# A change to a kernel

A Trainium2 kernel in Tile. Each change is traced through the code before it is run; then its result is given, and at the end why.

## The inputs

The reference program's inputs, by name, type and shape:

~~~text
x: float32 [4096, 256]
adj: float32 [4096, 4096]
L0_gnn_W: float32 [256, 256]
L0_gnn_a: float32 [128, 4]
L0_gnn_bias: float32 [1, 256]
L0_gnn_res_w: float32 [256, 256]
L0_gnn_res_b: float32 [256]
L1_gnn_W1: float32 [64, 256]
L1_gnn_W2: float32 [64, 64]
L1_gnn_W3: float32 [64, 256]
L1_gnn_U1: float32 [2, 256, 256]
L1_gnn_U2: float32 [2, 256, 256]
L1_gnn_ln_g: float32 [256]
L1_gnn_ln_b: float32 [256]
~~~

## The kernel

This version passes the check below. Parts that the changes do not touch are left out, as marked.

~~~python
from contextlib import ExitStack
import concourse.bass as bass
import concourse.tile as tile
from concourse import mybir
from concourse.masks import make_identity
from concourse._compat import with_exitstack
F32 = mybir.dt.float32
I32 = mybir.dt.int32
I16 = mybir.dt.int16
U8 = mybir.dt.uint8
BF16 = mybir.dt.bfloat16
F16 = mybir.dt.float16
# ... lines 13 to 23 left out
DA = 64
# ... lines 25 to 82 left out
):
    nc = tc.nc
    N = x.shape[0]
    NT = N // P
# ... lines 87 to 89 left out
    dram = ctx.enter_context(tc.tile_pool(name="dram", bufs=1, space=DRAM))
# ... lines 91 to 94 left out
    feats = ctx.enter_context(tc.tile_pool(name="feats", bufs=1))
    def room(name, dtype=F32):
        return feats.tile([P, NT, D + 2], dtype, tag="xf", name=name)
    xf = room("xf")[:, :, : D + 1]
# ... lines 99 to 101 left out
    def keys(name, dtype=F32R):
        return const.tile([P, N], dtype, tag="kT", name=name)
    landing, kT = keys("landing", F32), []
# ... lines 105 to 120 left out
    graph_attention(
        tc, x, xT, adjT, W, a, bias, res_w, res_b, ident, eps, w3, landing,
        lambda: kT.append(keys("kT")) or kT[0], xf, x1_d, src_d, mask_d, adj_d, narrow, load_weights,
# ... lines 124 to 130 left out
    with tc.If(missed != 0):
        xf = room("xf_again")[:, :, : D + 1]
        landing = keys("landing_again", F32)
# ... lines 134 to 143 left out
def graph_attention(
    ctx, tc, x, xT, adjT, W, a, bias, res_w, res_b, ident, eps, w3, landing, keys, xf, x1_d, src_d,
    mask_d, adj_d, narrow, load_more,
):
    nc = tc.nc
    N = x.shape[0]
    NT = N // P
    NB = N // 512
    HN = N // 2
    HT = HN // P
    HB = HN // 512
# ... lines 155 to 157 left out
    one = ctx.enter_context(tc.tile_pool(name="g_one", bufs=1))
    two = ctx.enter_context(tc.tile_pool(name="g_two", bufs=2))
    ps_acc = ctx.enter_context(tc.tile_pool(name="g_acc", bufs=1, space=PSUM))
    ps = ctx.enter_context(tc.tile_pool(name="g_ps", bufs=5, space=PSUM))
    def shorten(b):
        rows, cols = slice(b * 512, (b + 1) * 512), slice(HN, N)
# ... lines 164 to 182 left out
        rows = slice((h % 2) * F, (h % 2 + 1) * F)
# ... lines 184 to 188 left out
    more = two.tile([P, 4, F], F32, tag="part", name="more").rearrange("p q f -> p (q f)")
# ... lines 190 to 214 left out
    top = one.tile([P, 1], F32, name="top")
# ... lines 216 to 222 left out
    def sources(half):
# ... lines 224 to 234 left out
        for k, slope in enumerate((1.0 - NEG_SLOPE, -NEG_SLOPE) if by_factors else (None,)):
            row = two.tile([P, 512], F32, tag="2k", name=f"row{half}_{k}", bufs=4)
            if by_factors:
                nc.scalar.activation(row, sp, AF.Exp, scale=slope)
            else:
                nc.scalar.copy(row, sp)
# ... lines 241 to 257 left out
    def project_evict(t):
        vp = made.pop(t)
        nc.scalar.copy(v[:, t].rearrange("p h f -> p (h f)"), vp[:, :D])
# ... lines 261 to 267 left out
        rp = ps.tile([P, 512], F32, tag="m", name=f"rp{t}")
# ... lines 269 to 279 left out
    def bounds():
        ext = two.tile([P, 4 * H], F32, tag="part", name="ext")
# ... lines 282 to 284 left out
        ext_all = two.tile([P, 4 * H], F32, tag="part", name="ext_all")
        nc.gpsimd.partition_all_reduce(ext_all, ext, P, bass.bass_isa.ReduceOp.max)
        e4 = ext_all.rearrange("p (s k h) -> p s k h", s=2, k=2)
        if by_factors:
# ... lines 289 to 294 left out
            nc.vector.tensor_reduce(top, bound, AX.X, ALU.max)
            nc.vector.tensor_scalar(narrow, top, 60.0, None, ALU.is_le)
        else:
# ... lines 298 to 300 left out
            nc.vector.tensor_reduce(top, tot, AX.XY, ALU.max)
            nc.vector.tensor_scalar(shift, top, -1.0, 60.0, ALU.mult, ALU.add)
            nc.vector.tensor_scalar(shift, shift, 0.0, None, ALU.min)
    class Flat:
# ... lines 305 to 319 left out
        def evict(self):
            nc.scalar.copy(flat_sums[:, 1, :], self.fp[:, H : 2 * H])
            for k in range(2):
                src = self.fp[k * F : (k + 1) * F, k:H:2]
                for half in range(2):
                    nc.scalar.copy(flat_sums[half * F : (half + 1) * F, 0, k:H:2], src)
    def normalise(t0):
        mv = two.tile([P, 4, 2], F32, tag="mv", name=f"mv{t0}")
        for q in range(4):
            st = two.tile([P, 6], F32, tag="st", name=f"st{t0}_{q}")
# ... lines 330 to 347 left out
    class Keys:
        def __init__(self, b):
            self.b = b
        def transpose(self):
            self.tp = []
            for c in range(2):
                tp = ps.tile([P, 512], F32, tag="m", name=f"tpk{self.b}_{c}")
# ... lines 355 to 360 left out
                self.tp.append(tp)
        def copy(self):
            self.xt = []
            for c, tp in enumerate(self.tp):
                t = two.tile([P, 512], F32, tag="2k", name=f"xk{self.b}_{c}", bufs=4)
                nc.scalar.copy(t, tp)
                self.xt.append(t)
        def product(self):
# ... lines 369 to 377 left out
        def evict(self):
            if not kept:
                kept.append(keys())
            self.part = kept[0][:, self.b * 512 : (self.b + 1) * 512]
            nc.scalar.copy(self.part, self.kp)
# ... lines 383 to 385 left out
    class Head:
        def __init__(self, half, h):
            self.half, self.h, self.id = half, h, f"{half}_{h}"
# ... lines 389 to 401 left out
        def evict(self, k):
            t = two.tile([P, 512], F32, tag="2k", name=f"oT{self.id}_{k}", bufs=4)
# ... lines 404 to 406 left out
            else:
                nc.scalar.copy(t, self.acc[k])
            self.oT[k] = t
        def transpose(self, k):
            op = ps.tile([P, 512], F32, tag="m", name=f"op{self.id}_{k}")
# ... lines 412 to 419 left out
        def add(self, b):
            part = self.op[b // 2][:, :, (b % 2) * F : (b % 2 + 1) * F]
            t = two.tile([P, 4, F], F32, tag="part", name=f"part{self.id}_{b}")
# ... lines 423 to 432 left out
    class Piece:
        def __init__(self, head, j):
            self.head, self.j, self.id = head, j, f"{head.id}_{j}"
# ... lines 436 to 440 left out
                self.adj = two.tile([P, HN], F32, tag="adj", name=f"adj{self.id}", bufs=3)
# ... lines 442 to 454 left out
        def shorten(self):
            b, other = divmod((self.head.h - 1) * NT + self.j, 3 * NT // NB)
# ... lines 457 to 475 left out
                self.other = two.tile([P, HN], F32, tag="adj", name=f"other{self.id}", bufs=3)
# ... lines 477 to 502 left out
        def product(self):
            head, ends = self.head, dict(start=self.j == 0, stop=self.j == NT - 1)
            if self.j == 0:
                head.acc = [
                    ps_acc.tile([P, 512], F32, tag=f"acc{k}", name=f"acc{head.id}_{k}")
                    for k in range(3)
                ]
            parts = [
# ... lines 511 to 514 left out
            for k, at, weights, b in parts:
                nc.tensor.matmul(
                    head.acc[k][at : at + 32, :],
                    weights,
# ... lines 519 to 523 left out
    plan = []
    def at(time, part, *args):
        plan.append((time, len(plan), part, args))
    def carry_out():
        for _, _, part, args in sorted(plan, key=lambda e: e[:2]):
            part(*args)
        plan.clear()
    time = 0
# ... lines 532 to 535 left out
    for t in range(NT):
# ... lines 537 to 539 left out
        late = 1.7 if by_factors else 0.02
        at(when + late, project_evict, t)
        at(when + late + 0.001, residual_evict, t)
    at(NT - 8 if by_factors else -17, sources, 1)
    at(NT + 20 if by_factors else -16, bounds)
    for head in heads:
        at(max(time - 12, -6), head.load)
        for j in range(NT):
# ... lines 548 to 560 left out
            at(time + 0.6, piece.product)
# ... lines 562 to 571 left out
        for b in range(HB):
            at(time + 4.9 + b, head.add, b)
            if head.h == H - 1:
# ... lines 575 to 577 left out
                if keys is None:
                    continue
                parts = Keys(head.half * HB + b)
                at(time + 8.5 + k, parts.transpose)
                at(time + 9.7 + k, parts.copy)
                at(time + 10.6 + k, parts.product)
                at(time + 11.8 + k, parts.evict)
                at(time + 12.3 + k, parts.evict_rest)
# ... lines 586 to 588 left out
    ):
        carry_out()
CHUNK = 128
TOP = 8
# ... lines 593 to 597 left out
ROUNDS = (3, 6)
# ... lines 599 to 604 left out
EASY = 28
# ... lines 606 to 611 left out
):
    nc = tc.nc
    N = out.shape[0]
    NT = N // P
    NB = N // 512
    NC = N // CHUNK
    JC = 4
    one = ctx.enter_context(tc.tile_pool(name="f_one", bufs=1))
    two = ctx.enter_context(tc.tile_pool(name="f_two", bufs=2))
    big = ctx.enter_context(tc.tile_pool(name="f_big", bufs=3))
    tiny = ctx.enter_context(tc.tile_pool(name="f_tiny", bufs=3))
    ps = ctx.enter_context(tc.tile_pool(name="f_tr", bufs=5, space=PSUM))
    ps_one = ctx.enter_context(tc.tile_pool(name="f_ps", bufs=1, space=PSUM))
    us = []
    for k, u in enumerate((U1T, U2T)):
# ... lines 627 to 629 left out
        us.append(t)
# ... lines 631 to 647 left out
    gains = [
        row(f"gains{n}", [down for _, down, _ in e] + [e[-1][2]]) for n, e in enumerate(EST)
    ]
    aims = [
        row(f"aims{n}", [aim for aim, _, _ in e] + list(SHARES) * n) for n, e in enumerate(EST)
    ]
    xa = one.tile([P, NT, D + 1], F32, name="xa")
    nc.gpsimd.memset(xa[:, :, D : D + 1], 1.0)
# ... lines 656 to 665 left out
    OWN = NT - EASY
# ... lines 667 to 676 left out
        part = w[:, free : free + length]
        free += length
        return part
    diags = [spare(FEW * P).rearrange("p (k c) -> p k c", k=FEW) for _ in range(2)]
    hx = spare(HARD * D).rearrange("p (b d) -> p b d", d=D)
    before = spare(P)
# ... lines 683 to 687 left out
    nc.gpsimd.affine_select(
        before, every, pattern=[[1, P]], compare_op=ALU.is_gt, fill=0.0, base=0, channel_multiplier=-1
# ... lines 690 to 693 left out
    is_hard = one.tile([P, EASY], F32, name="is_hard")
    nc.gpsimd.memset(is_hard, 0.0)
    BATCH = 7
    def counted(name, pattern, base, step=0):
        t = one.tile([P, pattern[0][1]], F32, name=name)
        nc.gpsimd.iota(
            t, pattern=pattern, base=base, channel_multiplier=step, allow_small_or_imprecise_dtypes=True
        )
        return t
    ids = counted("ids", [[P, EASY]], 1, 1)
    places = spare(P)
    nc.gpsimd.iota(
        places, pattern=[[1, P]], base=-ROOM, channel_multiplier=0, allow_small_or_imprecise_dtypes=True
# ... lines 707 to 715 left out
    def transposed(src, name):
# ... lines 717 to 719 left out
        def copy():
            t = two.tile([P, 2, P], F32, tag="xt", name=f"t_{name}", bufs=3)
            nc.scalar.copy(t.rearrange("p c i -> p (c i)"), tp[:, : 2 * P])
            return t
        return copy
    class Parts:
        def __init__(self, n, i, src):
            self.n, self.i, self.src = n, i, src
        def first(self):
            name = f"{self.n}_{self.i}"
# ... lines 730 to 739 left out
        rows = slice(i * P, (i + 1) * P)
        nc.scalar.dma_start(adj32_d[rows], adjT[rows])
    def load_parts(n):
        if n == 0:
            low.append(room("low", F32R))
# ... lines 745 to 747 left out
        for b in range(NB):
# ... lines 749 to 753 left out
    def keys(b):
        xt = []
        for c in range(2):
            tp = ps.tile([P, 512], F32, tag="tr", name=f"tpk{b}_{c}")
            for q in range(4):
                nc.tensor.transpose(
                    tp[:, q * P : (q + 1) * P], xa[:, b * 4 + q, c * P : (c + 1) * P], ident
                )
            t = two.tile([P, 512], F32, tag="at", name=f"xkt{b}_{c}", bufs=3)
            if c:
                nc.scalar.copy(t, tp)
            else:
                nc.vector.tensor_copy(t, tp)
            xt.append(t)
# ... lines 768 to 772 left out
        part = kT[:, b * 512 : (b + 1) * 512]
        nc.scalar.copy(part, kp)
        nc.vector.tensor_tensor(part[DA:], kp[DA:, :], part[DA:], ALU.subtract)
    class RowTile:
        def __init__(self, n, i, hard=None):
            self.n, self.i, self.hard = n, i, hard
            self.id = f"{n}_{i}" if hard is None else f"{n}_h{hard}"
            self.cur = xa if n else xf
            self.at = FIRST + i if n else i - EASY if hard is None else OWN + hard
            self.own = hx[:, hard, :] if hard is not None else self.cur[:, i, :]
# ... lines 783 to 785 left out
        def front_transpose(self):
            self.xt_copy = transposed(self.own, f"x{self.id}")
# ... lines 788 to 796 left out
        def front_q1_copy(self):
            qp = self.qp1
            self.q1 = two.tile([DA, P], F32, tag="q1", name=f"q1_{self.id}", bufs=1)
            nc.scalar.copy(self.q1, qp[:DA, :P])
        def front_q(self):
            qp = ps_one.tile([P, 512], F32, tag="misc", name=f"qq{self.id}")
            nc.tensor.matmul(
                qp[:, :P], w2.rearrange("p k a -> p (k a)"), self.q1, start=True, stop=True
            )
            self.qp = qp[:, :P]
        def front_q_copy(self):
            self.q = two.tile([P, 2, P], F32R, tag="q", name=f"q_{self.id}")
            nc.scalar.copy(self.q[:, 0], self.qp)
        def front_q_rest(self):
            nc.vector.tensor_tensor(self.q[:, 1], self.qp, self.q[:, 0], ALU.subtract)
        def logits(self, b):
# ... lines 813 to 819 left out
            lp = self.lps[b] = ps.tile([P, 512], F32, tag="tr", name=f"lp{self.id}_{b}")
# ... lines 821 to 824 left out
        def logits_evict(self, b):
            nc.scalar.copy(self.p[:, b * 512 : (b + 1) * 512], self.lps.pop(b))
        def tops(self, src, b):
# ... lines 828 to 832 left out
        def top(self):
# ... lines 834 to 858 left out
        def exp_cand(self):
# ... lines 860 to 979 left out
        def lift(self):
# ... lines 981 to 985 left out
        def final(self):
# ... lines 987 to 989 left out
        def sort(self, k):
# ... lines 991 to 997 left out
            best = self.s[:, k * TOP : (k + 1) * TOP]
            nc.vector.max(best, self.src)
            if k < rounds - 1:
                nc.vector.match_replace(self.rest_of, best, self.src, 0.0)
                self.src = self.rest_of
        def edge(self):
# ... lines 1004 to 1041 left out
        def select(self):
# ... lines 1043 to 1053 left out
        def product_transpose(self, b):
            if b == 0:
                self.a_t = {}
            tp = ps.tile([P, 512], F32, tag="tr", name=f"tpa{self.id}_{b}")
# ... lines 1058 to 1064 left out
        def product_copy(self, b):
            tp = self.a_t[b]
            at = two.tile([P, 512], F32, tag="at", name=f"at{self.id}_{b}", bufs=3)
            if self.n == 0 and b % 4 == 3:
                nc.vector.tensor_copy(at, tp)
            else:
                nc.scalar.copy(at, tp)
            self.a_t[b] = at
        def product(self, b):
# ... lines 1074 to 1085 left out
        def product_evict(self):
            self.ax = two.tile([P, D + 1], F32, tag="rows", name=f"ax{self.id}", bufs=3)
            nc.scalar.copy(self.ax, self.ap[:, : D + 1])
        def product_out(self):
# ... lines 1090 to 1097 left out
            elif self.hard is None:
                nc.scalar.activation(xa[:, self.i, :D], self.ax[:, :D], AF.Copy, scale=rs)
# ... lines 1100 to 1108 left out
    class EasyTile(RowTile):
        def __init__(self, i):
            self.n, self.i, self.id = 0, i, f"e{i}"
            self.own, self.hard = xf[:, i, :], None
            self.k = i % 2
        def logits(self, b):
# ... lines 1115 to 1117 left out
            lp = self.lps[b] = ps.tile([P, 512], F32, tag="tr", name=f"lp{self.id}_{b}")
# ... lines 1119 to 1122 left out
        def best(self):
# ... lines 1124 to 1128 left out
        def find(self):
# ... lines 1130 to 1136 left out
        def exps(self):
            self.pe = self.tiny("pe", FEW)
            nc.scalar.activation(self.pe, self.tv, AF.Exp, bias=self.ntop)
        def weights(self):
# ... lines 1141 to 1165 left out
        def gather(self, k):
# ... lines 1167 to 1182 left out
        def store(self):
            rows = two.tile([P, D + 1], F32, tag="rows", name=f"ax{self.id}", bufs=3)[:, :D]
            nc.scalar.activation(rows, self.ap[:, :D], AF.Copy, scale=self.rs)
            nc.sync.dma_start(xa1_d[self.i * P : (self.i + 1) * P, :], rows)
    class HardRows:
        def __init__(self, part):
            self.tiles = range(part * BATCH, (part + 1) * BATCH)
            self.cols = slice(part * BATCH, (part + 1) * BATCH)
            self.last = part == EASY // BATCH - 1
            self.id = part
        def count(self):
            self.cp = ps_one.tile([P, 512], F32, tag="misc", name=f"hp{self.id}")
            nc.tensor.matmul(self.cp[:, :EASY], before, is_hard, start=True, stop=True)
            nc.tensor.matmul(self.cp[:, 32 : 32 + EASY], every, is_hard, start=True, stop=True)
        def place(self):
# ... lines 1198 to 1200 left out
            upto, own = small("upto", EASY), self.cp[:, 32 : 32 + EASY]
            nc.vector.tensor_tensor_scan(
                upto, own, minus.to_broadcast([P, EASY]), 0.0, ALU.add, ALU.max
            )
            if self.last:
                nc.vector.tensor_scalar(fits, upto[:, EASY - 1 :], float(ROOM), None, ALU.is_le)
            u = small("at", BATCH)
            nc.vector.tensor_tensor(u, upto[:, self.cols], own[:, self.cols], ALU.subtract)
# ... lines 1209 to 1219 left out
            block = small("block", BATCH)
            nc.vector.tensor_reduce(block, passed, AX.X, ALU.add)
            nc.vector.scalar_tensor_tensor(u, block, -float(P), u, ALU.mult, ALU.add)
# ... lines 1223 to 1227 left out
            nc.vector.tensor_tensor(
                self.cells, tall(blocks, HARD), wide(block, HARD), ALU.is_equal
# ... lines 1230 to 1233 left out
        def enter(self):
# ... lines 1235 to 1258 left out
    def load_xa(b):
        nc.sync.dma_start(
            xa[:, b * 4 : (b + 1) * 4, :D],
            xa1_d[b * 512 : (b + 1) * 512, :].rearrange("(q p) d -> p q d", p=P),
        )
    class Mix:
        def __init__(self, n, i):
            self.n, self.i, self.id = n, i, f"{n}_{i}"
            self.adj, self.in_parts = {}, True
        def load(self, jc):
            cols = slice(self.i * P, (self.i + 1) * P)
            def rows_of(src, dtype, length, tag, bufs):
                js = slice(jc * JC * P, (jc * JC + length) * P)
                t = two.tile(
                    [P, length, P], dtype, tag=tag, name=f"{tag}{self.id}_{jc}", bufs=bufs
# ... lines 1274 to 1286 left out
        def times(self, adj, j, start=False, stop=False):
            if self.in_parts:
                parts = [low[0][:, j, :], high[:, j, :]]
            else:
                parts = [xf[:, j, :]]
            for k, (a, part) in enumerate(zip(adj, parts)):
                nc.tensor.matmul(
# ... lines 1294 to 1297 left out
                    stop=stop and k == len(parts) - 1,
                )
        def mix(self, jc):
            if jc == 0:
                self.rp = ps_one.tile([P, 512], F32, tag="rp", name=f"rp{self.id}")
            a = self.adj.pop(jc)
            for jj in range(JC):
                j = jc * JC + jj
                self.times([part[:, jj, :] for part in a], j, start=j == 0)
        def evict(self):
            self.times([ident_r, ident8] if self.in_parts else [ident], self.i, stop=True)
            self.fx = two.tile([P, D + 1], F32, tag="rows", name=f"fx{self.id}", bufs=3)
            nc.scalar.copy(self.fx, self.rp[:, : D + 1])
        def done(self):
            rr = tiny.tile([P, 1], F32, tag="rr", name=f"rr{self.id}")
            nc.vector.reciprocal(rr, self.fx[:, D : D + 1])
            rows = self.fx[:, :D]
            nc.scalar.activation(rows, rows, AF.Copy, scale=rr)
            if self.n < STEPS - 1:
                nc.sync.dma_start(xf1_d[self.i * P : (self.i + 1) * P, :], rows)
                self.parts = Parts(1, self.i, rows)
                self.parts.first()
        def done_parts(self):
            if self.n < STEPS - 1:
                self.parts.second()
        def out_load(self):
            rows = slice(self.i * P, (self.i + 1) * P)
            self.xa2 = two.tile([P, D], F32, tag="xa2", name=f"xa2b{self.id}", bufs=1)
            nc.sync.dma_start(self.xa2, xa2_d[rows, :])
        def out_load_f(self):
            rows = slice(self.i * P, (self.i + 1) * P)
            self.xa2 = None
            self.xf1 = two.tile([P, D], F32, tag="xf1", name=f"xf1b{self.id}", bufs=1)
            nc.sync.dma_start(self.xf1, xf1_d[rows, :])
        def out_load_x(self):
            rows = slice(self.i * P, (self.i + 1) * P)
            self.res = two.tile([P, D], F32, tag="res", name=f"res{self.id}", bufs=2)
            nc.sync.dma_start(self.res, x1_d[rows, :])
        def out_transpose(self, k):
            src = xa[:, self.i, :D] if k == 2 else (self.xf1, self.fx[:, :D], None, self.xa2)[k]
            self.ot_copy = transposed(src, f"o{k}{self.id}")
        def out_copy(self):
            self.ot = self.ot_copy()
        def out_product(self, k):
            if k == 0:
                self.zp = ps_one.tile([P, 512], F32, tag="misc", name=f"zp{self.id}")
            u = us[k // 2][:, k % 2]
            for c in range(2):
                nc.tensor.matmul(
                    self.zp[:, :D],
                    self.ot[:, c, :],
                    u[:, c, :],
                    start=k == 0 and c == 0,
                    stop=k == 3 and c == 1,
                )
        def stats(self, name):
            st = tiny.tile([P, 6], F32, tag="st", name=f"st{name}{self.id}")
            nc.vector.bn_stats(st, self.h)
            self.mv = tiny.tile([P, 2], F32, tag="mv", name=f"mv{name}{self.id}")
            nc.vector.bn_aggr(self.mv, st)
            self.rstd = rsqrt_by_exp(
                nc, nc.gpsimd, tiny, self.mv[:, 1:2], eps, f"{name}{self.id}"
            )
        def scale(self):
            r = self.rstd()
            less = tiny.tile([P, 1], F32, tag="u", name=f"less{self.id}")
            nc.gpsimd.tensor_scalar(less, self.mv[:, 0:1], r, -1.0, ALU.mult, ALU.mult)
            nc.scalar.activation(self.h, self.h, AF.Identity, scale=r, bias=less)
        def out_sum(self):
            self.h = two.tile([P, D], F32, tag="h", name=f"h{self.id}", bufs=2)
            nc.vector.tensor_tensor(self.h, self.zp[:, :D], self.res, ALU.add)
            self.stats("a")
        def out_norm(self):
            self.scale()
            h = self.h
            nc.gpsimd.tensor_tensor(h, h, gb[:, 0, :], ALU.mult)
            nc.gpsimd.tensor_tensor(self.res, self.res, gb[:, 1, :], ALU.add)
            nc.gpsimd.tensor_tensor(h, h, self.res, ALU.add)
        def out_stats(self):
            self.stats("b")
        def out_store(self):
            self.scale()
# ... lines 1380 to 1385 stand in the diff
        dict(
            tops=lambda k: [("logits_evict", k[1])],
            top=lambda k: each("tops", *range(8)),
            exp=lambda k: each("tops", *range(8)) + each("spread", *k),
            exp_cand=lambda k: ["top"],
            scalars=lambda k: each("spread", 0, 1) + each("exp", 0, 1),
            scalars2=lambda k: ["scalars", "exp_cand"],
            estimate=lambda k: ["scalars2"] if k[0] == 0 else each("move", k[0] - 1),
            final=lambda k: ["lift"],
            sort=lambda k: ["final"] if k[0] == 0 else each("sort", k[0] - 1),
            edge=lambda k: each("sort", ROUNDS[0] - 1),
            select=lambda k: ["edge"],
            product_transpose=lambda k: ["select"],
        ),
        dict(
            top=lambda k: each("logits_evict", *range(8)),
            exp=lambda k: each("spread", *k),
            scalars=lambda k: each("spread", 0, 1) + each("exp", 0, 1),
            scalars2=lambda k: ["scalars"],
            estimate=lambda k: ["scalars2"] if k[0] == 0 else each("move", k[0] - 1),
            final=lambda k: ["lift"],
            tops=lambda k: ["final"],
            sort=lambda k: each("tops", *range(8)) if k[0] == 0 else each("sort", k[0] - 1),
            edge=lambda k: each("sort", ROUNDS[1] - 1),
            inside=lambda k: ["edge"],
            cut=lambda k: ["inside"],
            product_transpose=lambda k: each("cut", *range(4)),
        ),
    )
    BOTH = dict(
        logits=lambda k: ["front_q_rest"],
        spread=lambda k: ["top"],
        product_evict=lambda k: each("product", *range(8)),
        product_out=lambda k: ["product_evict"],
        best=lambda k: each("logits_evict", *range(8)),
        find=lambda k: ["best"],
        mass_half=lambda k: ["best"],
        exps=lambda k: ["best"],
        weights=lambda k: ["exps"] + each("mass_half", 0, 1),
        gather=lambda k: ["find"],
        add=lambda k: each("gather", *range(FEW)) + ["weights"],
        store=lambda k: ["add"],
        mix=lambda k: each("load", *k),
        evict=lambda k: each("mix", *range(8)),
        done=lambda k: ["evict"],
        out_transpose=lambda k: (["out_load_f"], ["done"], [], ["out_load"])[k[0]],
        out_sum=lambda k: each("out_product", 3) + ["out_load_x"],
        out_norm=lambda k: ["out_sum"],
        out_stats=lambda k: ["out_norm"],
        out_store=lambda k: ["out_stats"],
    )
    def at(time, part, *args, does=None, needs=()):
        owner, name = getattr(part, "__self__", None), part.__name__
        mine = getattr(owner, "id", None)
        def key(entry):
            entry, k = (entry, ()) if isinstance(entry, str) else (entry[0], (entry[1],))
            return type(owner), mine, entry, k
        table = {**BOTH, **(NEEDS[owner.n] if isinstance(owner, RowTile) else {})}
        needs = list(needs)
# ... lines 1445 to 1457 stand in the diff
            for need in needs:
                assert need in done, (does, need)
            part(*args)
            done.update(does)
        plan.clear()
    def place_product(t, time, T):
        space = T["space"]
        for k in range(8):
            at(time + k * space, t.product_transpose, k)
            at(time + k * space + T["late"], t.product_copy, k)
            at(min(time + k * space + T["lag"], time + 8 * space - 0.001), t.product, k)
        at(time + 8 * space + 0.001, t.product_evict)
        at(time + 8 * space + T["out"], t.product_out, does=("rows", t.id))
    def place_queries(t, time, T):
        at(time + T["qt"], t.front_transpose, needs=[("own", t.id)] if t.hard is not None else ())
        at(time + T["qt"] + T["qlate"], t.front_copy)
        at(time + T["q1"], t.front_q1)
        at(time + T["q1"] + T["qlate"], t.front_q1_copy)
        at(time + T["q2"], t.front_q)
        at(time + T["q2"] + T["qlate"], t.front_q_copy)
        at(time + T["q3"], t.front_q_rest)
    def place_mix(m, time, length):
        for jc in range(8):
            at(time + (jc - 3.5) * length / 8, m.load, jc)
            at(time + jc * (length - T2["gap"]) / 8 + T2["gap"], m.mix, jc, needs=[("parts", m.n)] if m.in_parts else ())
        at(time + length - 0.02, m.evict, does=("mixed", m.n, m.i))
        at(time + length + 0.12, m.done)
        at(time + length + 0.24, m.done_parts, does=("part", m.n + 1, m.i))
    def place_first(t, time):
        place_queries(t, time - 1, T1)
        for k in range(8):
            when = time + k // 2 * T1["apart"] + k % 2 * T1["block"]
            at(when + 0.01, t.logits, k, needs=[("eadd", i) for i in range(EASY if t.turn % 4 == 3 else 0)])
            at(when + T1["copy"], t.logits_evict, k)
            at(time + k // 2 * T1["apart"] + T1["tops"], t.tops, None, k)
        at(time + T1["top"], t.top)
        at(time + T1["spread0"], t.spread, 0)
        at(time + T1["exp_cand"], t.exp_cand)
        at(time + T1["spread1"], t.spread, 1)
        at(time + T1["exp0"], t.exp, 0)
        at(time + T1["exp1"], t.exp, 1)
        at(time + T1["scalars"], t.scalars)
        at(time + T1["scalars2"], t.scalars2)
        for k in range(len(EST[0])):
            at(time + T1[f"est{k}"], t.estimate, k)
            at(time + T1[f"est{k}"], t.join, k)
            at(time + T1[f"move{k}"], t.move, k)
        at(time + T1["lift"], t.lift, needs=[(RowTile, t.id, "move", (len(EST[0]) - 1,))])
        at(time + T1["final"], t.final, needs=[("w", t.before)] if t.before else ())
        for k in range(ROUNDS[0]):
            at(time + T1["sort"], t.sort, k, does=("w", t.id) if k == 0 else None)
        at(time + T1["edge"], t.edge)
        at(time + T1["select"], t.select)
        place_product(t, time + T1["product"], T1)
    def place_parts(i, time):
        parts = Parts(0, i, xf[:, i, :D])
# ... lines 1514 to 1524 stand in the diff
        for k in range(8):
            at(time + k * T["space"] + 0.005, t.logits, k)
            at(time + k * T["space"] + T["copy"], t.logits_evict, k)
        at(time + T["best"], t.best)
        at(time + T["find"], t.find)
        at(time + T["mass0"], t.mass_half, 0)
        at(time + T["mass1"], t.mass_half, 1)
        at(time + T["exps"], t.exps)
        free = [("eadd", t.i - 2)] if t.i > 1 else ()
        at(time + T["weights"], t.weights, does=("flags", t.i), needs=free)
        for k in range(FEW):
            at(time + T["gather"] + k * T["each"], t.gather, k, needs=free)
        at(time + T["add"], t.add, does=("eadd", t.i))
        at(time + T["store"], t.store, does=("rows", t.id))
    def place_hard(part, time):
        rows = HardRows(part)
        at(time, rows.count, needs=[("flags", i) for i in rows.tiles])
        at(time + 0.002, rows.place)
        at(time + TE["enter"], rows.enter)
        at(time + TE["enter"] + 0.002, rows.keep, does=("kept", part))
    def place_second(t, time):
        place_queries(t, time - 1, T2)
        for k in range(8):
            when = time + k // 2 * T2["apart"] + k % 2 * T2["block"]
            at(when + 0.01, t.logits, k)
            at(when + T2["copy"], t.logits_evict, k)
        at(time + T2["top"], t.top)
        for k in range(2):
            at(time + T2[f"spread{k}"], t.spread, k)
            at(time + T2[f"exp{k}"], t.exp, k)
        at(time + T2["scalars"], t.scalars)
        at(time + T2["scalars2"], t.scalars2)
        for k in range(len(EST[1])):
            if k:
                at(time + T2[f"move{k - 1}"] + 0.002, t.estimate_half, does=("est", t.id, k) if k == 1 else None)
            if k != 1:
                at(time + T2[f"est{k}"], t.estimate, k, does=("est", t.id, k))
            at(time + T2[f"join{k}"], t.join, k, does=("join", t.id, k), needs=[("est", t.id, k)])
            at(time + T2[f"move{k}"], t.move, k, needs=[("join", t.id, k)])
        at(time + T2["lift"], t.lift, needs=[("join", t.id, len(EST[1]) - 1), (RowTile, t.id, "move", (len(EST[1]) - 1,))])
        at(time + T2["final"], t.final, needs=[("w", f"1_{t.i - 1}")] if t.i else ())
        for b in range(8):
            at(time + T2["tops"], t.tops, w, b)
        for k in range(ROUNDS[1]):
            at(time + T2["sort"] + 0.018 * k, t.sort, k)
        at(time + T2["edge"], t.edge)
        at(time + T2["inside"], t.inside)
        for k in range(4):
            at(time + T2["cut"] + 0.04 * k, t.cut, k, does=("w", t.id) if k == 3 else None)
        place_product(t, time + T2["product"], T2)
    def place_out(m, time):
        at(time + 0.03, m.out_load, needs=[("rows", f"1_{m.i}")])
        at(time - 0.3, m.out_load_f)
        at(time + 0.3, m.out_load_x)
        for k in range(4):
            at(time + 0.01 + 0.09 * k, m.out_transpose, k)
            at(time + 0.01 + 0.09 * k + T2["olate"], m.out_copy)
            at(time + 0.07 + 0.09 * k, m.out_product, k)
        at(time + 0.36, m.out_sum)
        at(time + 0.54, m.out_norm)
        at(time + 0.74, m.out_stats)
        at(time + 0.92, m.out_store)
    mixes = [[Mix(n, i) for i in range(NT)] for n in range(STEPS)]
    first = list(mixes[0])
    engines = mybir.EngineType
    with tc.manual_schedule(
        engines={engines.PE, engines.Activation, engines.DVE, engines.Pool}
    ):
        E = TE["period"]
        for i in range(EASY):
            place_easy(EasyTile(i), i * E)
        for part in range(EASY // BATCH):
            place_hard(part, (part + 1) * BATCH * E + TE["ranks"])
        end = EASY * E
        dense = [RowTile(0, EASY + k) for k in range(3)]
        dense += [RowTile(0, None, k) for k in range(HARD)]
        dense += [RowTile(0, i) for i in range(EASY + 3, NT)]
        for k, t in enumerate(dense):
            t.turn, t.before = k, k and dense[k - 1].id
            place_first(t, end + TE["dense"] + k)
        listed_at = end + TE["ranks"] + TE["enter"] + 0.06
        at(listed_at, read_list, does="read", needs=[("kept", k) for k in range(EASY // BATCH)])
        for b in range(HARD):
            at(listed_at + 0.01 + 0.03 * b, load_hard, b, does=("own", f"0_h{b}"), needs=["read"])
        end += len(dense) + TE["dense"]
        for i in range(NT):
            place_parts(i, TE["parts"] + i * (end - 1) / NT)
        for b in range(EASY // 4):
            at(end + 3 + TE["xa"] + b * TE["xa_each"], load_xa, b, does=("xa", b), needs=[("rows", f"0_h{k}") for k in range(HARD)] + [("rows", f"e{i}") for i in range(4 * b, 4 * b + 4)])
        for k in range(3):
            first[0].in_parts = False
            place_mix(first.pop(0), TE["mix"] + TE["stretch"] * k, TE["stretch"])
# ... lines 1617 to 1623 stand in the diff
        place_mix(first.pop(0), -2, 1)
        at(-0.8, load_parts, 0, does=("parts", 0), needs=[(kind, i) if kind == "long" else (kind, 0, i) for i in range(NT) for kind in ("part", "long")] + [("rows", t.id) for t in dense])
        for i in range(NT):
            place_second(RowTile(1, i), i)
        time = 0.0
        while first:
            place_mix(first.pop(0), time, T2["mix"])
            time += T2["mix"]
        at(time + 0.45, load_parts, 1, does=("parts", 1), needs=[("part", 1, i) for i in range(NT)] + [("mixed", 0, i) for i in range(NT)])
        time += 0.5
        free = 0.0
        for i, m in enumerate(mixes[1]):
            time = max(time, i + 3.4)
            place_mix(m, time, T2["mix"])
            time += T2["mix"]
            free = -(-(max(time + 0.04, i + 4.04, free) - 0.041) // 0.5) * 0.5 + 0.04
            place_out(m, free)
            free += 0.5
        carry_out()
    z = all_z[:, :, 1]
    checks = one.tile([P, SEARCHED + 1], F32, name="checks")
    ok = checks[:, :SEARCHED]
    nc.vector.scalar_tensor_tensor(ok, z, TOP_P * (1.0 - TOL), all_m, ALU.mult, ALU.is_le)
    nc.vector.tensor_tensor(all_m, all_m, all_e, ALU.subtract)
    also = one.tile([P, SEARCHED], F32, name="also")
    nc.vector.scalar_tensor_tensor(also, z, TOP_P * (1.0 + TOL), all_m, ALU.mult, ALU.is_gt)
    nc.vector.tensor_tensor(ok, ok, also, ALU.mult)
    nc.vector.tensor_tensor(also, all_e, all_h, ALU.is_gt)
    nc.vector.tensor_tensor(ok, ok, also, ALU.mult)
    count = one.tile([P, 1], F32, name="count")
    hard_ok = checks[:, OWN:FIRST]
    nc.vector.tensor_tensor(hard_ok, hard_ok, unused, ALU.max)
    nc.vector.tensor_copy(checks[:, SEARCHED:], fits)
    nc.vector.tensor_reduce(count, checks, AX.X, ALU.add)
    nc.vector.tensor_tensor(count, count, narrow, ALU.mult)
    cp = ps_one.tile([P, 512], F32, tag="misc", name="cp")
    nc.tensor.matmul(cp[:1, :1], count, ones, start=True, stop=True)
    nc.vector.tensor_scalar(
        flag[0:1, :], cp[:1, :1], -1.0, float((SEARCHED + 1) * P), ALU.mult, ALU.add
    )
@with_exitstack
def nucleus_general(
    ctx, tc, adjT, w1, w2, w3, kT, U1T, U2T, ln_g, ln_b, ident, eps, xf, x1_d, xf1_d, out
):
    nc = tc.nc
    N = out.shape[0]
    NT = N // P
    NB = N // 512
    JC = 4
    one = ctx.enter_context(tc.tile_pool(name="n_one", bufs=1))
    two = ctx.enter_context(tc.tile_pool(name="n_two", bufs=2))
    three = ctx.enter_context(tc.tile_pool(name="n_three", bufs=3))
    tiny = ctx.enter_context(tc.tile_pool(name="n_tiny", bufs=8))
    ps_lg = ctx.enter_context(tc.tile_pool(name="n_lg", bufs=2, space=PSUM))
    ps_tr = ctx.enter_context(tc.tile_pool(name="n_tr", bufs=2, space=PSUM))
    ps_one = ctx.enter_context(tc.tile_pool(name="n_ps", bufs=1, space=PSUM))
    us = []
    for k, u in enumerate((U1T, U2T)):
        t = one.tile([P, STEPS, 2, D], F32, name=f"u{k}")
        for n in range(STEPS):
            nc.sync.dma_start(t[:, n], u[n].rearrange("(c p) o -> p c o", p=P))
        us.append(t)
    gb = one.tile([P, 2, D], F32, name="gb")
    nc.sync.dma_start(gb[:, 0, :], ln_g.to_broadcast([P, D]))
    nc.sync.dma_start(gb[:, 1, :], ln_b.to_broadcast([P, D]))
    first = one.tile([P, 1], F32, name="first")
    nc.vector.memset(first, FIRST_CANDIDATE)
    minus = one.tile([P, 1], F32, name="minus")
    nc.vector.memset(minus, -1.0)
    xa = one.tile([P, NT, D + 1], F32, name="xa")
    nc.gpsimd.memset(xa[:, :, D : D + 1], 1.0)
    junk_v = one.tile([P, N], U8, name="junk_v")
    junk_s = one.tile([P, N], U8, name="junk_s")
    def transposed(src, name, tag, bufs):
        tp = ps_tr.tile([P, 512], F32, tag="tr", name=f"tp_{name}")
        for c in range(2):
            nc.tensor.transpose(tp[:, c * P : (c + 1) * P], src[:, c * P : (c + 1) * P], ident)
        t = two.tile([P, 2, P], F32, tag=tag, name=f"t_{name}", bufs=bufs)
        nc.scalar.copy(t.rearrange("p c i -> p (c i)"), tp[:, : 2 * P])
        return t
    def keys(cur, n):
        for b in range(NB):
            xt = one.tile([P, 2, 512], F32, tag="xkt", name=f"xkt{n}_{b}")
            for c in range(2):
                tp = ps_tr.tile([P, 512], F32, tag="tr", name=f"tpk{n}_{b}_{c}")
# ... lines 1709 to 1712 left out
                if c:
                    nc.scalar.copy(xt[:, c, :], tp)
                else:
                    nc.vector.tensor_copy(xt[:, c, :], tp)
            kp = ps_lg.tile([P, 512], F32, tag="lg", name=f"kp{n}_{b}")
# ... lines 1718 to 1721 left out
            half, at = divmod(b, NB // 2)
            rows = slice(half * DA, (half + 1) * DA)
            nc.vector.tensor_copy(kT[rows, at * 512 : (at + 1) * 512], kp[rows, :])
    class RowTile:
        def __init__(self, n, i):
            self.n, self.i, self.id = n, i, f"{n}_{i}"
            self.cur = xa if n else xf
        def front_transpose(self):
            self.xt = transposed(self.cur[:, self.i, :], f"x{self.id}", "xt", 5)
        def front_q1(self):
# ... lines 1732 to 1736 left out
            self.q1 = two.tile([DA, P], F32, tag="q1", name=f"q1_{self.id}", bufs=1)
            nc.scalar.copy(self.q1, qp[:DA, :P])
        def front_q(self):
            qp = ps_one.tile([P, 512], F32, tag="misc", name=f"qq{self.id}")
            nc.tensor.matmul(
                qp[:, :P], w2.rearrange("p k a -> p (k a)"), self.q1, start=True, stop=True
            )
            self.q = two.tile([P, P], F32, tag="q", name=f"q_{self.id}")
            nc.scalar.copy(self.q, qp[:, :P])
        def front_logits(self):
            self.p = three.tile([P, N], F32, tag="p", name=f"p{self.id}")
            for b in range(NB):
                half, at = divmod(b, NB // 2)
                rows = slice(half * DA, (half + 1) * DA)
                lp = ps_lg.tile([P, 512], F32, tag="lg", name=f"lp{self.id}_{b}")
# ... lines 1752 to 1754 left out
                nc.scalar.copy(self.p[:, b * 512 : (b + 1) * 512], lp)
        def front_exp(self):
            top = tiny.tile([P, 1], F32, tag="top", name=f"top{self.id}")
            nc.vector.tensor_reduce(top, self.p, AX.X, ALU.max, negate=True)
            self.z = tiny.tile([P, 1], F32, tag="z", name=f"z{self.id}")
            nc.scalar.activation(self.p, self.p, AF.Exp, bias=top, accum_out=self.z)
# ... lines 1761 to 1774 left out
        def search(self):
            self.cand = first
            for b in range(NBITS - 1, -1, -1):
                name = f"{self.id}_{b}"
# ... lines 1779 to 1794 left out
        def select(self):
            edge = self.cand
            side = one.tile([P, N], BF16, tag="side", name=f"side{self.id}")
            nc.vector.tensor_scalar(side, self.p, edge, -(2.0**60), ALU.subtract, ALU.mult)
            tie = one.tile([P, N], BF16, tag="tie", name=f"tie{self.id}")
            nc.vector.tensor_scalar(tie, side, 0.0, None, ALU.is_equal)
            m = self.minus_mass(edge, ALU.is_lt, f"e{self.id}")
            re = tiny.tile([P, 1], F32, tag="re", name=f"re{self.id}")
            nc.vector.reciprocal(re, edge)
# ... lines 1804 to 1813 left out
        def product(self):
            self.ap = ps_one.tile([P, 512], F32, tag="ap", name=f"ap{self.id}")
            for b in range(NB):
                tp = ps_tr.tile([P, 512], F32, tag="tr", name=f"tpa{self.id}_{b}")
# ... lines 1818 to 1823 left out
                at = three.tile([P, 512], F32, tag="at", name=f"at{self.id}_{b}")
                nc.scalar.copy(at, tp)
# ... lines 1826 to 1834 left out
        def product_out(self):
# ... lines 1836 to 1840 left out
            else:
                dst = xa[:, self.i, :D]
            nc.scalar.activation(dst, self.ap[:, :D], AF.Copy, scale=rs)
        def out_products(self):
            i, s = self.i, self.id
            self.res = two.tile([P, D], F32, tag="res", name=f"res{s}", bufs=3)
            nc.sync.dma_start(self.res, x1_d[i * P : (i + 1) * P, :])
            parts = [
# ... lines 1849 to 1854 left out
            for k, (u, t) in enumerate(parts):
# ... lines 1856 to 1888 left out
    def diffuse(pair):
# ... lines 1890 to 1893 left out
        for jc in range(NT // JC):
            adj = two.tile([P, JC, 2 * P], F32, tag="adj", name=f"adj{s}_{jc}")
# ... lines 1896 to 1919 left out
    for n in range(STEPS):
        last = n == STEPS - 1
        if n:
            for b in range(NB):
# ... lines 1924 to 1927 left out
        keys(xa if n else xf, n)
        tiles = [RowTile(n, i) for i in range(NT)]
        t0 = tiles[0]
        for part in (
            t0.front_transpose, t0.front_q1, t0.front_q, t0.front_logits, t0.front_exp, t0.front_scale
        ):
# ... lines 1934 to 1937 left out
        for s in range(NT + 3):
            at = {}
            def place(k, part):
                at.setdefault(k, []).append(part)
            if 0 <= s - 2 < NT:
                t = tiles[s - 2]
                place(5, t.product)
# ... lines 1945 to 1972 left out
            if before is not None:
                assert next(before, None) is None
                tiles[s - 1].select()
def kernel(**inputs):
# ... lines 1977 to 2002 left out
    args = [
        nc.dram_tensor(k, a.shape, mybir.dt.from_np(a.dtype), kind="ExternalInput").ap()
        for k, a in arrays.items()
    ]
    args.append(nc.dram_tensor("out_y", x.shape, F32, kind="ExternalOutput").ap())
    with tile.TileContext(nc) as tc:
        tile_graph_layers(tc, *args)
    r = run_bass_kernel_spmd(nc, [arrays], core_ids=[0])
    return r.results[0]["out_y"]
~~~

## The check

Each version is built for the chip and then run in the instruction-level simulator with its race detector on. The run must end, and the outputs must be finite and agree with the reference within bounds. A version can fail by a data race, a semaphore race, a deadlock, NaN or inf, wrong values, a read of memory that it has not written, or a refusal by the build. The simulator fills memory that was never written with NaN and refuses most reads of bytes that still belong to an earlier tile. Tile gives a tile its slot at its first write; tiles of one tag take their slots in the order in which the code first writes them, while other ready work may be reordered; a deadlock over slots is found when the kernel is built. The race detector takes semaphore waits and drains, with what follows from them, as order. Queue order serves between TensorE's matmuls and transposes, except in the row-tile case below; on another engine it does not order a compute instruction's write after an earlier compute instruction's read, whatever the distance. It also counts as data races, when nothing orders them, two engines on one PSUM bank and 32-partition quadrant, reads included; two matmuls from different row tiles of one tiling mode into one bank and quadrant; and two Pool instructions in which different Q7 cores both read or both write the same 16 partitions, the cores being counted from each operand's start partition. A wait on an engine's compute instruction covers its earlier compute instructions. Most reads of SBUF or PSUM bytes last written under another tensor's name are refused, padding included.

## Change 1, to the kernel above

~~~diff
--- before.py
+++ after.py
@@ -1380,6 +1380,7 @@
             nc.sync.dma_start(out[self.i * P : (self.i + 1) * P, :], self.h)
     plan = []
     done = set()
+    base, unit = 0.0, 1.0
     def each(name, *ks):
         return [(name, k) for k in ks]
     NEEDS = (
@@ -1445,13 +1446,8 @@
         if owner is not None and name in table:
             needs += [key(entry) for entry in table[name](args)]
         own = (type(owner), mine, name, args[-1:] if name == "tops" else args)
-        plan.append((time, len(plan), part, args, (does, own), needs))
-    T1 = dict(
-        tops=0.105, top=0.882, spread0=1.093, exp_cand=1.477, spread1=0.939, exp0=1.191,
-        exp1=1.362, scalars=1.492, scalars2=1.591, est0=1.594, move0=1.610, est1=1.754,
-        move1=1.853, lift=1.861, final=1.897, sort=1.983, edge=2.281, select=2.299, product=2.548,
-        lag=0.218, out=0.344, qt=0.253, q1=0.460, q2=0.612, q3=0.680, space=0.125, apart=0.250, split=0.300, copy=0.011, block=0.001, late=0.001, qlate=0.001,
-    )
+        plan.append((base + unit * time, len(plan), part, args, (does, own), needs))
+    T1 = dict(tops=0.105, top=0.882, spread0=1.098, exp_cand=1.51, spread1=0.981, exp0=1.142, exp1=1.326, scalars=1.492, scalars2=1.591, est0=1.605, move0=1.71, est1=1.754, move1=1.853, lift=1.861, final=1.9, sort=1.985, edge=2.222, select=2.303, product=2.482, lag=0.234, out=0.381, qt=0.283, q1=0.498, q2=0.612, q3=0.68, space=0.114, apart=0.25, split=0.524, copy=0.037, block=0.001, late=0.001, qlate=0.004)
     T2 = dict(top=0.474, spread0=0.655, spread1=0.568, exp0=0.655, exp1=0.583, scalars=0.750, scalars2=0.774, est0=0.798, join0=0.810, move0=0.832, join1=0.945, move1=1.091, est2=1.179, join2=1.232, move2=1.461, lift=1.520, final=1.648, tops=1.651, sort=1.843, edge=1.977, inside=2.135, cut=2.221, product=2.354, lag=0.090, out=0.060, qt=-0.048, q1=0.440, q2=0.457, q3=0.528, space=0.067, apart=0.074, mix=0.576, copy=0.045, late=0.001, qlate=0.001, olate=0.001, block=0.001, gap=0.072)
     def carry_out():
         for _, _, part, args, does, needs in sorted(plan, key=lambda e: e[:2]):
@@ -1514,11 +1510,7 @@
         at(time, parts.first)
         at(time + 0.06, parts.second, does=("part", 0, i))
         at(time + 0.1, lengthen, i, does=("long", i))
-    TE = dict(
-        period=0.5, qt=-0.7, q1=-0.6, q2=-0.5, q3=-0.45, qlate=0.01, space=0.055, copy=0.011, best=0.5,
-        find=0.72, mass0=0.8, mass1=0.95, exps=1.02, weights=1.2, gather=1.0, each=0.03, add=1.5, store=1.62,
-        dense=0.3, enter=0.25, ranks=0.8, mix=0.5, stretch=4.0, parts=0.0, xa=-0.4, xa_each=0.05, tail=0.0,
-    )
+    TE = dict(period=0.481, qt=-0.75, q1=-0.652, q2=-0.474, q3=-0.429, qlate=0.01, space=0.055, copy=0.011, best=0.511, find=0.629, mass0=0.991, mass1=0.94, exps=0.994, weights=1.26, gather=0.953, each=0.03, add=1.565, store=1.771, dense=0.282, ranks=1.288, mix=0.5, stretch=3.808, parts=-0.034, xa=-0.394, xa_each=0.112, tail=0.005, enter=0.25, joint=6.5)
     def place_easy(t, time):
         T = TE
         place_queries(t, time, T)
@@ -1617,7 +1609,7 @@
         for s in (end, end + 1, end + 2):
             first[0].in_parts = False
             place_mix(first.pop(0), s + TE["tail"], 1)
-        carry_out()
+        base, unit = end + TE["joint"], 1.9
         for b in range(NB):
             at(-2 + b / NB, keys, b, needs=[("xa", b) if 4 * b < EASY else ("rows", f"0_{NT - 1}")])
         first[0].in_parts = False
~~~

### Trace

1. The hunks, in order.
 - Hunk 1 adds the closure variables `base, unit = 0.0, 1.0`.
 - Hunk 2 has `at` store `base + unit * time`, and gives T1 new times.
 - Hunk 3 gives TE new times (`ranks`, `stretch`, `tail=0.005`, `joint=6.5` and others).
 - Hunk 4 replaces the `carry_out()` between the phases by `base, unit = end + TE["joint"], 1.9`. Both phases are now sorted in one plan. Touched by this: kT, xa, xf and its tag "xf", the adj tags, PSUM tags "tr", "misc" and "rp", and every tile of both phases.

2. Do the closure variables work? `at` only reads `base` and `unit`. Both assignments stand in the enclosing function, one of them inside the `with`, so later calls see the new pair. The entry keeps its six fields in their old places, and sorting uses `e[:2]`. The names resolve correctly.

3. T1: could an assertion `need in done` fail?
 - Queries, relative to time-1: 0.283, 0.287, 0.498, 0.502, 0.612, 0.616, 0.68, all before logits at 1.01.
 - Copies come at 0.037 and 0.038 in each pair, with tops at 0.105.
 - top 0.882, spread1 0.981, spread0 1.098, exp0 1.142, exp1 1.326, scalars 1.492, exp_cand 1.51, scalars2 1.591.
 - est0 1.605, move0 1.71, est1 1.754, move1 1.853, lift 1.861, final 1.9, sort 1.985, edge 2.222, select 2.303, product 2.482.
 - `final` needs ("w", before), made at 0.985 on this clock. Every need comes earlier.

4. TE: the same question.
 - The last logits copy is at 7*0.055+0.011 = 0.396, then best 0.511, find 0.629, gather 0.953, mass 0.94 and 0.991, exps 0.994, weights 1.26, add 1.565, store 1.771.
 - The need ("eadd", i-2) is met at 1.565-0.962 = 0.603, before gather.
 - With e as the end of the easy tiles, the flags of tile 27 come at e+0.779 and `count` at e+1.288. `keep` is at e+1.54 and `read_list` at e+1.598.
 - The first hard tile's transpose is at e+0.282+3-0.717 = e+2.565, after load_hard 0 at e+1.608. Later tiles come 1 apart and their loads 0.03 apart. These needs hold.

5. The joint, with `end` after `end += len(dense) + TE["dense"]`. Second-phase time t lands at end+6.5+1.9t.
 - `load_xa` b is at end+2.606+0.112b, and `keys` b at end+2.7+0.2375b. For b=0 that is 2.606 against 2.7, and for b=6 it is 3.278 against 4.125.
 - keys 7 needs the rows of the last dense tile: end-1+2.482+0.912+0.381 = end+2.775, against end+4.3625.
 - `load_xa` needs the hard rows. The last hard tile stands one before the final dense tile, so its rows come at end+1.775.
 - No assertion fires here.

6. Are values lost when kT or xf change hands? The last first-phase logits are before end, and the first key write is at end+2.7. `load_parts(0)`, which calls `room("low", F32R)` in the one-slot tag "xf", is at end+6.5-1.52 = end+4.98. The last printed reader of xf is the evict of the mix at -2: -1.02 gives end+4.562. Second-phase front_transpose of tile 0 is at end+6.5-1.048*1.9 = end+4.509, after keys 7. These orders survive the merge.

7. PSUM tag "rp". It comes from `ps_one`, opened with `bufs=1`, and `self.rp = ps_one.tile([P, 512], F32, tag="rp", ...)` has no override. It is taken in `mix` when jc == 0. `place_mix` puts mix jc at time + jc*(length-0.072)/8 + 0.072, and evict at time+length-0.02. Do two mixes overlap?
 - Among first-phase mixes: the one at end+0.005 evicts at end+0.985, and the next starts at end+1.077. The stretched ones are 3.808 apart and 3.808 long. Neither overlaps.
 - The third tail mix has time = end+2.005. Its jc=0 is at end+2.077, jc=6 at end+2.773, jc=7 at end+2.889, evict at end+2.985.
 - The mix placed by `place_mix(first.pop(0), -2, 1)` has jc=0 at end+6.5+1.9*(-1.928) = end+2.8368.
 - The sorted order is therefore: old mix 6 (2.773), new mix 0 (2.8368), old mix 7 (2.889), old evict (2.985).

8. Can the build still serve this order? At 2.8368 the new "rp" tile gets its first write, a matmul with start. The only slot is held by the third tail mix's tile. That tile is released after all its accessors, which include the matmuls of old mix 7, those of `evict` (`self.times(..., stop=True)`) and the ScalarE `nc.scalar.copy(self.fx, self.rp[...])`.
 The schedule is `manual_schedule` with `engines.PE` in its set, so those matmuls stand behind the new first write on the same engine. The new matmul waits for the slot, and the matmuls that would free it wait behind the new one. First writes of one tag also follow the written order, so no other order helps. This is a closed cycle.

9. Did the removed `carry_out()` prevent this? It emitted all first-phase parts, including the old evict, before any second-phase part was sorted, so the two "rp" tiles were apart whatever their times. Now only the offset 6.5 separates them, and it leaves the new start 0.148 ahead of the old evict.

10. Other places. Adj loads also interleave: new jc=0 at end+1.869 against old jc=7 at end+2.4425. The slot counts of those tags are in left-out lines, so nothing is concluded. The "misc" users each take the slot and copy soon after; front_q_copy and front_q_rest of dense tiles lie before end. Second-phase queries start at end+4.5, past them.

11. Weighing. All traced assertions pass, so tracing of the plan completes. Then the slot cycle on "rp" in steps 7 and 8 is certain, independent of timing or data, and is met at build time before any value exists. The forecast is a deadlock over the single "rp" PSUM slot.

Verdict before the run: it deadlocks (chance of passing: 4 in 100).

### Result

The version deadlocked.

~~~text
DeadlockException: Deadlock detected!
Tile short0_7_4_12444 (needed by I-12445, InstDMACopy from kernel.py::1275) is waiting for a slot of tag 'short' of pool 'f_two' (bufs=2); all of that tag's slots are held by short0_7_0_12419, short0_7_2_12425.
Tile res1_2_20993 (needed by I-20994, InstDMACopy from kernel.py::1335) is waiting for a slot of tag 'res' of pool 'f_two' (bufs=2); all of that tag's slots are held by res1_0_20125, res1_1_20704.
Tile low_12388 (needed by I-12391, InstDMACopy from kernel.py::751) is waiting for a slot of tag 'xf' of pool 'feats' (bufs=1); all of that tag's slots are held by xf_71.
Tile xf1b1_1_20335 (needed by I-20336, InstDMACopy from kernel.py::1331) is waiting for a slot of tag 'xf1' of pool 'f_two' (bufs=1); all of that tag's slots are held by xf1b1_0_19784.
Tile rp0_6_12178 (needed by I-12179, InstMatmult from kernel.py::1293) is waiting for a slot of tag 'rp' of pool 'f_ps' (bufs=1); all of that tag's slots are held by rp0_5_12066.
Tile adj0_5_7_12134 (needed by I-12135, InstDMACopy from kernel.py::1275) is waiting for a slot of tag 'adj' of pool 'f_two' (bufs=3); all of that tag's slots are held by adj0_6_0_12031, adj0_6_1_12071, adj0_6_2_12118.
If the tiles on a line above must be live at the same time, raise bufs= for their tag or give some of them another tag.
  line 2000, in kernel: with tile.TileContext(nc) as tc:
~~~

## Trying a fix

Steps 7 and 8 found it: `rp0_6` waits for the slot of `rp0_5`. Step 10's open adj interleaving is a second cycle: `adj0_5_7` waits behind `adj0_6_0` to `adj0_6_2`, bufs=3. `joint` must pass 6.649 for rp; 7.074 keeps the adj loads apart.

~~~diff
--- before.py
+++ after.py
@@ -1511,5 +1511,5 @@
         at(time + 0.06, parts.second, does=("part", 0, i))
         at(time + 0.1, lengthen, i, does=("long", i))
-    TE = dict(period=0.481, qt=-0.75, q1=-0.652, q2=-0.474, q3=-0.429, qlate=0.01, space=0.055, copy=0.011, best=0.511, find=0.629, mass0=0.991, mass1=0.94, exps=0.994, weights=1.26, gather=0.953, each=0.03, add=1.565, store=1.771, dense=0.282, ranks=1.288, mix=0.5, stretch=3.808, parts=-0.034, xa=-0.394, xa_each=0.112, tail=0.005, enter=0.25, joint=6.5)
+    TE = dict(period=0.481, qt=-0.75, q1=-0.652, q2=-0.474, q3=-0.429, qlate=0.01, space=0.055, copy=0.011, best=0.511, find=0.629, mass0=0.991, mass1=0.94, exps=0.994, weights=1.26, gather=0.953, each=0.03, add=1.565, store=1.771, dense=0.282, ranks=1.288, mix=0.5, stretch=3.808, parts=-0.034, xa=-0.394, xa_each=0.112, tail=0.005, enter=0.25, joint=7.1)
     def place_easy(t, time):
         T = TE
~~~

With `joint=7.1` mix 6 starts at end+3.437, after the old evict at end+2.985, and its first adj load at end+2.469 follows `adj0_5_7` at end+2.4425. The other waiting tiles belong to the second phase, whose inner order is unchanged. The phases still overlap in one plan. No space is added. The risk is a fault of the new T1 or TE times in left-out lines that this deadlock hid. Chance of passing: 77 in 100.

The patched version passed the check.

The run confirms that `joint=7.1` cures the deadlock for the check; the patched version was not run on a chip. "`joint` must pass 6.649 for rp" is slightly off: the bound is 6.6482. Past it `adj0_6_2` already sorts behind `adj0_5_7`, so 7.1 leaves slack. It gives up overlap: `keys` starts at end+3.3, after the last `load_xa` at end+3.278, and only four of mix 6's loads still sort before that. Every other part of the second phase sorts after the whole first phase, as it did with `carry_out()`, so "The phases still overlap in one plan" holds for those four loads alone. No offset between 6.6482 and 7.1 was run.

## Why change 1 failed

One tag's slots are handed out in the order in which the code first writes its tiles, and a matmul that waits for a slot holds back the later matmuls on the manually ordered PE. This comes from the rules of the check and from `manual_schedule`. So a later phase's first write to a one-slot tag must not stand, on such an engine, ahead of an instruction that must run before the earlier holder is released. The adj wait closes its cycle through the same `rp` slot. Before the change, `carry_out()` wrote out the earlier phase completely first.

On a chip. The build stops while the instructions are being ordered, so no program exists and nothing reaches a chip.

The trace in hindsight. Steps 7 and 8 decided it, and they hold on recount, as does the lead of 0.148 in step 9. Step 10 left the adj tags open because their slot counts were in left-out lines. Its times 1.869 and 2.4425 are right, and the message shows the adj wait as a second link of the same knot. Step 6's order for `low` holds on recount (4.98 after 4.562); the `xf` line was downstream of the stuck mixes, since the patched version passes with `load_parts` only shifted along with `joint`.

To carry over. When a barrier such as `carry_out()` between two separately sorted plans is replaced by a time offset, compute for each tag with few slots whether a tile of the later phase can hold a slot, or wait for one, ahead of work that must run before that slot is released. Overlap alone is no fault: in the patched plan `adj0_6_0` is loaded at end+2.469, before old mix 7 at end+2.889 reads its `adj` tile.
